# A change to a kernel

A Trainium2 kernel in Tile for eight cores. Each change is traced through the code before it is run; then its result is given, and at the end why.

## The inputs

From the reference program:

~~~python
kernel_name = 'mk_conv_seq_d2_conv_nchw64_dc40f8'
~~~

The reference program's inputs, by name, type and shape, before any split over the cores:

~~~text
x: bfloat16 [4, 64, 80, 80]
L0_conv_mask: bfloat16 [1, 1, 80, 80]
L1_conv_mask: bfloat16 [1, 1, 80, 80]
~~~

## The kernel

This version passes the check below.

~~~python
import numpy as np
import concourse.bass as bass
import concourse.tile as tile
from concourse import mybir
BF = mybir.dt.bfloat16
F32 = mybir.dt.float32
ACTF = mybir.ActivationFunctionType
ALU = mybir.AluOpType
AX = mybir.AxisListType
PSUM = bass.MemoryType.PSUM
W = 41
M0 = 42
FL = 1856
NT = 13
SC = 10.0
ESC = 1e-4
GRP = [list(range(8))]
def input_shard_spec():
    return {"x": ("core_a", None, None, None)}
def _tables():
    ident = np.eye(128, dtype=np.float32)
    offs = [dy * W + dx for dy in (-1, 0, 1) for dx in (-1, 0, 1)]
    band = np.zeros((3, 128, 128), np.float32)
    for k in (-1, 0, 1):
        for m in range(128):
            for d in offs:
                r = m + d - 128 * k
                if 0 <= r < 128:
                    band[k + 1, r, m] = 1.0
    valid = np.zeros((128, 14), np.float32)
    for t in range(14):
        for p in range(128):
            l = 128 * t + p
            y, x = divmod(l, W)
            valid[p, t] = 0.0 if (y < 40 and x < 40) else -30000.0
    flag = np.ones((8, 128), np.float32)
    flag[3] = 0.0
    flag[7] = 0.0
    return ident, band, valid, flag
def kernel(tc, ins, outs):
    nc = tc.nc
    x = ins["x"]
    out = outs[0]
    ident_np, band_np, valid_np, flag_np = _tables()
    cst = np.concatenate([ident_np, band_np[0], band_np[1], band_np[2], np.full((128, 128), 0.125, np.float32), valid_np], axis=1)
    d_cst = nc.inline_tensor(cst.astype(np.float32))
    d_flag = nc.inline_tensor(flag_np.reshape(8 * 128, 1))
    pid = nc.partition_id()
    q = pid % 4
    g4 = nc.s_assert_within((pid // 4) * 4, 0, 4)
    with tc.tile_pool(name="const", bufs=1) as cp, \
         tc.tile_pool(name="big", bufs=2) as bp, \
         tc.tile_pool(name="img", bufs=1) as ip, \
         tc.tile_pool(name="small", bufs=2) as sp, \
         tc.tile_pool(name="pg", bufs=3, space=PSUM) as pg, \
         tc.tile_pool(name="po", bufs=1, space=PSUM) as po, \
         tc.tile_pool(name="pm", bufs=2, space=PSUM) as pm:
        C = cp.tile([128, 654], F32, name="C")
        nc.gpsimd.dma_start(C[:], d_cst[:])
        flag = cp.tile([128, 1], F32, name="flag")
        nc.gpsimd.dma_start(flag[:], d_flag[bass.ds(pid * 128, 128), :])
        identF = C[:, 0:128]
        bandF = [C[:, 128 * (k + 1):128 * (k + 2)] for k in range(3)]
        eighth = C[:, 512:640]
        vbias = C[:, 640:654]
        identB = cp.tile([128, 128], BF, name="identB")
        nc.vector.tensor_copy(identB[:], identF)
        ones32 = cp.tile([128, 32], BF, name="ones32")
        nc.vector.memset(ones32[:], 1.0)
        half = cp.tile([128, 14], F32, name="half")
        nc.vector.memset(half[:], 0.5)
        def rows41(ap, r0, n):
            return ap[:, M0 + W * r0: M0 + W * (r0 + n)].rearrange("p (a b) -> p a b", b=W)
        def unit(PB, u):
            Fa = bp.tile([128, FL], BF, name="Fa")
            Fb = bp.tile([128, FL], BF, name="Fb")
            Fc = bp.tile([67, FL], BF, name="Fc")
            Fd = bp.tile([67, FL], BF, name="Fd")
            f = PB[1][0:64]
            nc.gpsimd.memset(Fa[64:128, FL - 64:FL], 0.0)
            nc.gpsimd.memset(Fb[64:128, FL - 64:FL], 0.0)
            nc.gpsimd.memset(Fc[64:67, :], 0.0)
            nc.gpsimd.memset(Fd[64:67, :], 0.0)
            nc.sync.dma_start(Fa[0:64, :], f)
            nc.sync.dma_start(Fa[64:128, 0:FL - 1], PB[1][0:64, 1:FL])
            nc.sync.dma_start(Fb[0:64, :], f)
            nc.sync.dma_start(Fb[64:128, 0:FL - W], PB[1][0:64, W:FL])
            nc.sync.dma_start(Fc[0:64, :], f)
            nc.sync.dma_start(Fd[0:64, :], f)
            bT = bp.tile([128, 14, 2, 128], BF, name="bT")
            for v in (1, 0):
                for h in range(2):
                    pt = pm.tile([128, 8, 128], BF, name="pt", tag="pm")
                    lo, hi = 8 * h, min(14, 8 * h + 8)
                    for t in range(lo, hi):
                        nc.tensor.transpose(pt[:, t - lo, :], PB[v][:, M0 + 128 * t:M0 + 128 * t + 128], identB[:])
                    nc.vector.tensor_copy(bT[:, lo:hi, v, :], pt[:, 0:hi - lo, :])
            C2 = sp.tile([128, 16], F32, name="C2")
            nc.vector.memset(C2[:], 0.0)
            sq = sp.tile([128, 14, 64], F32, name="sq")
            nc.vector.tensor_tensor(sq[:], bT[:, :, 1, 0:64], bT[:, :, 1, 0:64], op=ALU.mult)
            nc.vector.reduce_sum(C2[:, 1:15], sq[:], axis=AX.X)
            pn = pm.tile([128, 512], F32, name="pn", tag="pm")
            for k in range(3):
                nc.tensor.matmul(pn[:, 0:14], bandF[k], C2[:, k:k + 14], start=(k == 0), stop=(k == 2))
            n2 = sp.tile([128, 14], F32, name="n2")
            nc.vector.tensor_scalar(n2[:], pn[:, 0:14], ESC * ESC, None, op0=ALU.max)
            xn = sp.tile([128, 14], F32, name="xn")
            nc.gpsimd.tensor_tensor(xn[:], n2[:], half[:], op=ALU.pow)
            sl = sp.tile([128, 14], F32, name="sl")
            nc.vector.reciprocal(sl[:], xn[:])
            nc.vector.tensor_scalar(sl[:], sl[:], SC, None, op0=ALU.mult)
            xhl = sp.tile([128, 28], BF, name="xhl")
            nc.vector.tensor_copy(xhl[:, 0:14], xn[:])
            nc.vector.tensor_tensor(xhl[:, 14:28], xn[:], xhl[:, 0:14], op=ALU.subtract)
            xp = pm.tile([28, 1024], BF, name="xp", tag="pm")
            nc.tensor.transpose(xp[:, 0:128], xhl[:], identB[:])
            xr = sp.tile([28, 2, 128], BF, name="xr")
            nc.vector.tensor_copy(xr[:, 0, :], xp[:, 0:128])
            nc.vector.tensor_scalar(xr[:, 1, :], xp[:, 0:128], -1.0, None, op0=ALU.mult)
            o = M0 + 42
            L = FL - o
            for row, (lo, sgn, T) in enumerate([(0, 0, Fc), (0, 0, Fc), (14, 0, Fc)]):
                nc.scalar.dma_start(T[64 + row:65 + row, o:o + 1664], xr[lo:lo + 13, 0, :])
            for row, lo in enumerate([0, 14, 0]):
                nc.scalar.dma_start(Fd[64 + row:65 + row, o:o + 1664], xr[lo:lo + 13, 1, :])
                nc.scalar.dma_start(Fd[64 + row:65 + row, o + 1664:FL], xr[lo + 13:lo + 14, 1, 0:FL - o - 1664])
            A = bp.tile([128, 13, 12, 42], BF, name="A")
            nc.gpsimd.memset(A[:, :, 0, :], 0.0)
            nc.gpsimd.memset(A[:, :, :, 0:1], 0.0)
            nc.gpsimd.memset(A[:, :, :, 41:42], 0.0)
            def mv(F, K, off):
                a = F[0:K, bass.ds(q * 410 + (M0 + off), 451)]
                return a.rearrange("p (a b) -> p a b", b=W)[:, :, 0:40]
            Zp = pg.tile([128, 512], F32, name="Zp", tag="z", bufs=1)
            for t in range(NT):
                P = pg.tile([128, 512], F32, name="P")
                Pv = P[:, 0:440].rearrange("p (a b) -> p a b", b=40)
                for i, dy in enumerate((-1, 0, 1)):
                    off = dy * W - 1
                    nc.tensor.matmul(Pv, Fa[:, M0 + 128 * t + off:M0 + 128 * t + off + 128], mv(Fa, 128, off), start=(i == 0), stop=False)
                off = -W + 1
                nc.tensor.matmul(Pv, Fb[:, M0 + 128 * t + off:M0 + 128 * t + off + 128], mv(Fb, 128, off), start=False, stop=False)
                off = W + 1
                nc.tensor.matmul(Pv, Fc[:, M0 + 128 * t + off:M0 + 128 * t + off + 128], mv(Fd, 67, off), start=False, stop=True)
                nc.scalar.activation(A[:, t, 1:12, 1:41], Pv, ACTF.Exp, bias=vbias[:, t:t + 1], scale=sl[:, t:t + 1])
            for t in range(NT):
                gq = t % 4
                nc.tensor.matmul(Zp[32 * gq:32 * gq + 32, 0:440].rearrange("p (a b) -> p a b", b=40), ones32[:], A[:, t, 1:12, 1:41], start=(t < 4), stop=(t >= 9), skip_group_check=True)
            Zs = sp.tile([128, 440], F32, name="Zs")
            nc.vector.tensor_scalar(Zs[:], Zp[:, 0:440], 1e-20, None, op0=ALU.add)
            Zb = pm.tile([128, 512], F32, name="Zb", tag="pm")
            nc.tensor.matmul(Zb[:, 0:440], eighth, Zs[:], start=True, stop=True)
            R32 = sp.tile([128, 440], F32, name="R32")
            nc.vector.reciprocal(R32[:], Zb[:, 0:440])
            R = sp.tile([128, 11, 40], BF, name="R")
            nc.vector.tensor_copy(R[:].rearrange("p a b -> p (a b)"), R32[:])
            nc.vector.tensor_scalar(R[:, 10, :], R32[:, 400:440], flag[:, 0:1], None, op0=ALU.mult)
            for t in range(NT):
                nc.vector.tensor_tensor(A[:, t, 1:12, 1:41], A[:, t, 1:12, 1:41], R[:], op=ALU.mult)
            Af = A[:].rearrange("p t a b -> p t (a b)")
            B = bp.tile([128, 14, 462], BF, name="B", bufs=1)
            nc.gpsimd.memset(B[0:41, 0, :], 0.0)
            nc.gpsimd.memset(B[:, 13, :], 0.0)
            nc.sync.dma_start(B[41:128, 0:13, :], Af[0:87, :, 0:462])
            nc.sync.dma_start(B[0:41, 1:14, :], Af[87:128, :, 0:462])
            nc.vector.tensor_tensor(B[:, 0:13, :], B[:, 0:13, :], Af[:, :, 42:504], op=ALU.add)
            D = bp.tile([128, 14, 462], BF, name="D", bufs=1)
            nc.gpsimd.memset(D[0:1, 0, :], 0.0)
            nc.sync.dma_start(D[1:128, :, 1:462], B[0:127, :, 0:461])
            nc.sync.dma_start(D[0:1, 1:14, 1:462], B[127:128, 0:13, 0:461])
            nc.vector.tensor_tensor(D[:, :, 1:462], D[:, :, 1:462], B[:, :, 1:462], op=ALU.add)
            O = []
            for v in range(2):
                Ov = po.tile([128, 512], F32, name=f"O{v}")
                O.append(Ov)
                for t in range(14):
                    K = 128 if t < 13 else 17
                    nc.tensor.matmul(Ov[:, 0:451].rearrange("p (a b) -> p a b", b=W), bT[0:K, t, v, :], D[0:K, t, :].rearrange("p (a b) -> p a b", b=42)[:, :, 1:42], start=(t == 0), stop=(t == 13))
            return [o_[:, 0:451].rearrange("p (a b) -> p a b", b=W) for o_ in O]
        PBs = [[[ip.tile([128, FL], BF, name=f"PB{L}{b}{v}") for v in range(2)] for b in range(2)] for L in range(2)]
        for b in range(2):
            X = bp.tile([128, 40, 80], BF, name="X", bufs=1)
            nc.sync.dma_start(X[0:64], x[b, :, 0:80:2, :])
            nc.sync.dma_start(X[64:128], x[b, :, 1:80:2, :])
            for v in (1, 0):
                P_ = PBs[0][b][v]
                nc.gpsimd.memset(P_[:], 0.0)
                nc.vector.tensor_copy(rows41(P_[0:64], 0, 40)[:, :, (1 - v):(1 - v) + 40], X[0:64, :, (1 - v):80:2])
                nc.vector.tensor_copy(rows41(P_[64:128], 1, 40)[:, :, (1 - v):(1 - v) + 40], X[64:128, :, (1 - v):80:2])
        every = [ip.tile([128, 8, 902], BF, name=f"every{b}") for b in range(2)]
        for b in range(2):
            O = unit(PBs[0][b], b)
            PL = sp.tile([128, 2, 451], BF, name="PL")
            nc.vector.memset(PL[:], 0.0)
            for v in range(2):
                dst = PL[:, v, :].rearrange("p (a b) -> p a b", b=W)
                nc.vector.tensor_copy(dst[:, :, (1 - v):(1 - v) + 40], O[v][:, :, (1 - v):(1 - v) + 40])
            with tc.collective(replica_groups=GRP, shared_outs=[every[b][:]], sems=1) as cc:
                (recv,) = cc.sems
                inc = cc.remote_dma_broadcast_einops(every[b][:], PL[:].rearrange("p a b -> p (a b)"), remote_sem=recv, repeat="R p f -> S p R f")
                cc.wait_inc(recv, inc, acquire=[every[b][:]])
            for v in range(2):
                P_ = PBs[1][b][v]
                nc.gpsimd.memset(P_[:], 0.0)
                nc.sync.dma_start(P_[:, M0 + W:M0 + W + 1640].rearrange("p (a b) -> p a b", b=410), every[b][:, bass.ds(g4, 4), v * 451 + 41:v * 451 + 451])
                nc.sync.dma_start(P_[:, M0:M0 + W].unsqueeze(1), every[b][:, bass.ds(g4, 1), v * 451:v * 451 + 41])
                nc.vector.memset(P_[0:64, M0 + 40 * W:M0 + 41 * W], 0.0)
                nc.vector.memset(P_[64:128, M0:M0 + W], 0.0)
        ev2 = [e[:].rearrange("p r f -> p (r f)")[:, 0:7040].rearrange("p (r f) -> p r f", f=880) for e in every]
        for b in range(2):
            O = unit(PBs[1][b], 2 + b)
            Y = sp.tile([128, 11, 80], BF, name="Y")
            for v in range(2):
                nc.vector.tensor_copy(Y[:, :, (1 - v):80:2], O[v][:, :, (1 - v):(1 - v) + 40])
            with tc.collective(replica_groups=GRP, shared_outs=[ev2[b]], sems=1) as cc:
                (recv,) = cc.sems
                inc = cc.remote_dma_broadcast_einops(ev2[b], Y[:].rearrange("p a b -> p (a b)"), remote_sem=recv, repeat="R p f -> S p R f")
                cc.wait_inc(recv, inc, acquire=[ev2[b]])
            for r in range(8):
                bb, qq = 2 * (r // 4) + b, r % 4
                s = ev2[b][:, r, :].rearrange("p (a b) -> p a b", b=80)
                j0 = 0 if qq == 0 else 1
                j1 = 10 if qq == 3 else 11
                nc.sync.dma_start(out[bb, :, 20 * qq + 2 * j0:20 * qq + 2 * j1 - 1:2, :], s[0:64, j0:j1, :])
                nc.sync.dma_start(out[bb, :, 20 * qq + 1:20 * qq + 20:2, :], s[64:128, 1:11, :])
~~~

## The check

Each version is built for the chip and then run in the instruction-level simulator with its race detector on. The run must end, and the outputs must be finite and agree with the reference within bounds. A version can fail by a data race, a semaphore race, a deadlock, NaN or inf, wrong values, a read of memory that it has not written, or a refusal by the build. The simulator fills memory that was never written with NaN and refuses most reads of bytes that still belong to an earlier tile. Tile gives a tile its slot at its first write; tiles of one tag take their slots in the order in which the code first writes them, while other ready work may be reordered; a deadlock over slots is found when the kernel is built.

## Change 1, to the kernel above

~~~diff
--- before.py
+++ after.py
@@ -15,6 +15,8 @@
 SC = 10.0
 ESC = 1e-4
 GRP = [list(range(8))]
+CH = [(0, 3), (3, 6), (6, 9), (9, 11), (11, 13)]
+XO = M0 + 42
 def input_shard_spec():
     return {"x": ("core_a", None, None, None)}
 def _tables():
@@ -42,7 +44,7 @@
     x = ins["x"]
     out = outs[0]
     ident_np, band_np, valid_np, flag_np = _tables()
-    cst = np.concatenate([ident_np, band_np[0], band_np[1], band_np[2], np.full((128, 128), 0.125, np.float32), valid_np], axis=1)
+    cst = np.concatenate([ident_np, valid_np, band_np[0], band_np[1], band_np[2]], axis=1)
     d_cst = nc.inline_tensor(cst.astype(np.float32))
     d_flag = nc.inline_tensor(flag_np.reshape(8 * 128, 1))
     pid = nc.partition_id()
@@ -55,38 +57,61 @@
          tc.tile_pool(name="pg", bufs=3, space=PSUM) as pg, \
          tc.tile_pool(name="po", bufs=1, space=PSUM) as po, \
          tc.tile_pool(name="pm", bufs=2, space=PSUM) as pm:
-        C = cp.tile([128, 654], F32, name="C")
-        nc.gpsimd.dma_start(C[:], d_cst[:])
+        def rows41(ap, r0, n):
+            return ap[:, M0 + W * r0: M0 + W * (r0 + n)].rearrange("p (a b) -> p a b", b=W)
+        Xs = []
+        for b in range(2):
+            X = ip.tile([128, 40, 80], BF, name=f"X{b}")
+            nc.sync.dma_start(X[0:64], x[b, :, 0:80:2, :])
+            Xs.append(X)
+            nc.sync.dma_start(X[64:128], x[b, :, 1:80:2, :])
+        C = cp.tile([128, 526], F32, name="C")
+        nc.gpsimd.dma_start(C[:, 0:142], d_cst[:, 0:142])
+        nc.gpsimd.dma_start(C[:, 142:526], d_cst[:, 142:526])
         flag = cp.tile([128, 1], F32, name="flag")
         nc.gpsimd.dma_start(flag[:], d_flag[bass.ds(pid * 128, 128), :])
-        identF = C[:, 0:128]
-        bandF = [C[:, 128 * (k + 1):128 * (k + 2)] for k in range(3)]
-        eighth = C[:, 512:640]
-        vbias = C[:, 640:654]
+        vbias = C[:, 128:142]
+        bandF = [C[:, 142 + 128 * k:270 + 128 * k] for k in range(3)]
         identB = cp.tile([128, 128], BF, name="identB")
-        nc.vector.tensor_copy(identB[:], identF)
+        nc.vector.tensor_copy(identB[:], C[:, 0:128])
         ones32 = cp.tile([128, 32], BF, name="ones32")
         nc.vector.memset(ones32[:], 1.0)
-        half = cp.tile([128, 14], F32, name="half")
-        nc.vector.memset(half[:], 0.5)
-        def rows41(ap, r0, n):
-            return ap[:, M0 + W * r0: M0 + W * (r0 + n)].rearrange("p (a b) -> p a b", b=W)
-        def unit(PB, u):
+        eighth = cp.tile([128, 128], BF, name="eighth")
+        nc.vector.memset(eighth[:], 0.125)
+        As = [ip.tile([128, 13, 12, 42], BF, name=f"A{b}") for b in range(2)]
+        Bs = [ip.tile([128, 14, 462], BF, name=f"B{b}") for b in range(2)]
+        Ds = [ip.tile([128, 14, 462], BF, name=f"D{b}") for b in range(2)]
+        for b in range(2):
+            nc.gpsimd.memset(As[b][:, :, 0, :], 0.0)
+            nc.gpsimd.memset(As[b][:, :, :, 0:1], 0.0)
+            nc.gpsimd.memset(As[b][:, :, :, 41:42], 0.0)
+            nc.gpsimd.memset(Bs[b][:, 13, :], 0.0)
+        def new_PB(b):
+            PB = [ip.tile([128, FL], BF, name=f"PB{b}{v}") for v in range(2)]
+            for v in range(2):
+                P_ = PB[v]
+                nc.gpsimd.memset(P_[:, 0:M0 + W], 0.0)
+                nc.gpsimd.memset(P_[:, M0 + 40 * W:FL], 0.0)
+                c = 40 if v == 1 else 0
+                nc.gpsimd.memset(rows41(P_[:], 0, 41)[:, :, c:c + 1], 0.0)
+            return PB
+        def prep(PB):
+            s = {}
             Fa = bp.tile([128, FL], BF, name="Fa")
             Fb = bp.tile([128, FL], BF, name="Fb")
             Fc = bp.tile([67, FL], BF, name="Fc")
-            Fd = bp.tile([67, FL], BF, name="Fd")
+            Fd = bp.tile([67, 451], BF, name="Fd")
             f = PB[1][0:64]
-            nc.gpsimd.memset(Fa[64:128, FL - 64:FL], 0.0)
-            nc.gpsimd.memset(Fb[64:128, FL - 64:FL], 0.0)
-            nc.gpsimd.memset(Fc[64:67, :], 0.0)
-            nc.gpsimd.memset(Fd[64:67, :], 0.0)
-            nc.sync.dma_start(Fa[0:64, :], f)
+            nc.gpsimd.memset(Fa[64:128, FL - 2:FL], 0.0)
+            nc.gpsimd.memset(Fb[64:128, FL - 42:FL], 0.0)
+            nc.gpsimd.memset(Fc[64:67, 0:XO], 0.0)
+            nc.gpsimd.memset(Fc[64:67, XO + 1664:FL], 0.0)
+            nc.vector.tensor_copy(Fa[0:64, :], f)
             nc.sync.dma_start(Fa[64:128, 0:FL - 1], PB[1][0:64, 1:FL])
-            nc.sync.dma_start(Fb[0:64, :], f)
+            nc.vector.tensor_copy(Fb[0:64, :], f)
             nc.sync.dma_start(Fb[64:128, 0:FL - W], PB[1][0:64, W:FL])
-            nc.sync.dma_start(Fc[0:64, :], f)
-            nc.sync.dma_start(Fd[0:64, :], f)
+            nc.vector.tensor_copy(Fc[0:64, :], f)
+            nc.sync.dma_start(Fd[0:64, :], PB[1][0:64, bass.ds(q * 410 + XO, 451)])
             bT = bp.tile([128, 14, 2, 128], BF, name="bT")
             for v in (1, 0):
                 for h in range(2):
@@ -94,133 +119,171 @@
                     lo, hi = 8 * h, min(14, 8 * h + 8)
                     for t in range(lo, hi):
                         nc.tensor.transpose(pt[:, t - lo, :], PB[v][:, M0 + 128 * t:M0 + 128 * t + 128], identB[:])
-                    nc.vector.tensor_copy(bT[:, lo:hi, v, :], pt[:, 0:hi - lo, :])
-            C2 = sp.tile([128, 16], F32, name="C2")
-            nc.vector.memset(C2[:], 0.0)
-            sq = sp.tile([128, 14, 64], F32, name="sq")
-            nc.vector.tensor_tensor(sq[:], bT[:, :, 1, 0:64], bT[:, :, 1, 0:64], op=ALU.mult)
-            nc.vector.reduce_sum(C2[:, 1:15], sq[:], axis=AX.X)
-            pn = pm.tile([128, 512], F32, name="pn", tag="pm")
-            for k in range(3):
-                nc.tensor.matmul(pn[:, 0:14], bandF[k], C2[:, k:k + 14], start=(k == 0), stop=(k == 2))
-            n2 = sp.tile([128, 14], F32, name="n2")
-            nc.vector.tensor_scalar(n2[:], pn[:, 0:14], ESC * ESC, None, op0=ALU.max)
-            xn = sp.tile([128, 14], F32, name="xn")
-            nc.gpsimd.tensor_tensor(xn[:], n2[:], half[:], op=ALU.pow)
-            sl = sp.tile([128, 14], F32, name="sl")
-            nc.vector.reciprocal(sl[:], xn[:])
-            nc.vector.tensor_scalar(sl[:], sl[:], SC, None, op0=ALU.mult)
-            xhl = sp.tile([128, 28], BF, name="xhl")
-            nc.vector.tensor_copy(xhl[:, 0:14], xn[:])
-            nc.vector.tensor_tensor(xhl[:, 14:28], xn[:], xhl[:, 0:14], op=ALU.subtract)
-            xp = pm.tile([28, 1024], BF, name="xp", tag="pm")
-            nc.tensor.transpose(xp[:, 0:128], xhl[:], identB[:])
-            xr = sp.tile([28, 2, 128], BF, name="xr")
-            nc.vector.tensor_copy(xr[:, 0, :], xp[:, 0:128])
-            nc.vector.tensor_scalar(xr[:, 1, :], xp[:, 0:128], -1.0, None, op0=ALU.mult)
-            o = M0 + 42
-            L = FL - o
-            for row, (lo, sgn, T) in enumerate([(0, 0, Fc), (0, 0, Fc), (14, 0, Fc)]):
-                nc.scalar.dma_start(T[64 + row:65 + row, o:o + 1664], xr[lo:lo + 13, 0, :])
-            for row, lo in enumerate([0, 14, 0]):
-                nc.scalar.dma_start(Fd[64 + row:65 + row, o:o + 1664], xr[lo:lo + 13, 1, :])
-                nc.scalar.dma_start(Fd[64 + row:65 + row, o + 1664:FL], xr[lo + 13:lo + 14, 1, 0:FL - o - 1664])
-            A = bp.tile([128, 13, 12, 42], BF, name="A")
-            nc.gpsimd.memset(A[:, :, 0, :], 0.0)
-            nc.gpsimd.memset(A[:, :, :, 0:1], 0.0)
-            nc.gpsimd.memset(A[:, :, :, 41:42], 0.0)
-            def mv(F, K, off):
-                a = F[0:K, bass.ds(q * 410 + (M0 + off), 451)]
+                    if h == 0:
+                        nc.vector.tensor_copy(bT[:, lo:hi, v, :], pt[:, 0:hi - lo, :])
+                    else:
+                        nc.scalar.copy(bT[:, lo:hi, v, :], pt[:, 0:hi - lo, :])
+                if v == 1:
+                    C2 = sp.tile([128, 16], F32, name="C2")
+                    nc.vector.memset(C2[:], 0.0)
+                    sq = sp.tile([128, 14, 64], F32, name="sq")
+                    nc.vector.tensor_tensor(sq[:], bT[:, :, 1, 0:64], bT[:, :, 1, 0:64], op=ALU.mult)
+                    nc.vector.reduce_sum(C2[:, 1:15], sq[:], axis=AX.X)
+                    pn = pm.tile([128, 512], F32, name="pn", tag="pm")
+                    for k in range(3):
+                        nc.tensor.matmul(pn[:, 0:14], bandF[k], C2[:, k:k + 14], start=(k == 0), stop=(k == 2))
+                    n2 = sp.tile([128, 14], F32, name="n2")
+                    nc.vector.tensor_scalar(n2[:], pn[:, 0:14], ESC * ESC, None, op0=ALU.max)
+                    xn = sp.tile([128, 14], F32, name="xn")
+                    nc.scalar.activation(xn[:], n2[:], ACTF.Ln)
+                    nc.scalar.activation(xn[:], xn[:], ACTF.Exp, scale=0.5)
+                    rx = sp.tile([128, 14], F32, name="rx")
+                    nc.vector.reciprocal(rx[:], xn[:])
+                    nc.vector.tensor_tensor(rx[:], rx[:], n2[:], op=ALU.mult)
+                    nc.vector.tensor_tensor(xn[:], xn[:], rx[:], op=ALU.add)
+                    nc.vector.tensor_scalar(xn[:], xn[:], 0.5, None, op0=ALU.mult)
+                    sl = sp.tile([128, 14], F32, name="sl")
+                    nc.vector.reciprocal(sl[:], xn[:])
+                    nc.vector.tensor_scalar(sl[:], sl[:], SC, None, op0=ALU.mult)
+                    xhl = sp.tile([128, 28], BF, name="xhl")
+                    nc.vector.tensor_copy(xhl[:, 0:14], xn[:])
+                    nc.vector.tensor_tensor(xhl[:, 14:28], xn[:], xhl[:, 0:14], op=ALU.subtract)
+                    xp = pm.tile([28, 1024], BF, name="xp", tag="pm")
+                    nc.tensor.transpose(xp[:, 0:128], xhl[:], identB[:])
+                    xr = sp.tile([28, 2, 128], BF, name="xr")
+                    nc.vector.tensor_copy(xr[:, 0, :], xp[:, 0:128])
+                    nc.vector.tensor_scalar(xr[:, 1, :], xp[:, 0:128], -1.0, None, op0=ALU.mult)
+                    for row, lo in enumerate([0, 0, 14]):
+                        nc.scalar.dma_start(Fc[64 + row:65 + row, XO:XO + 1664], xr[lo:lo + 13, 0, :])
+                    Xn = sp.tile([67, 1792], BF, name="Xn")
+                    for row, lo in enumerate([0, 14, 0]):
+                        nc.scalar.dma_start(Xn[64 + row:65 + row, :], xr[lo:lo + 14, 1, :])
+                    nc.scalar.dma_start(Fd[64:67, :], Xn[64:67, bass.ds(q * 410, 451)])
+            s.update(Fa=Fa, Fb=Fb, Fc=Fc, Fd=Fd, bT=bT, sl=sl)
+            return s
+        def gram(s, A):
+            Fa, Fb, Fc, Fd, sl = s["Fa"], s["Fb"], s["Fc"], s["Fd"], s["sl"]
+            def mv(F, off):
+                a = F[:, bass.ds(q * 410 + (M0 + off), 451)]
                 return a.rearrange("p (a b) -> p a b", b=W)[:, :, 0:40]
-            Zp = pg.tile([128, 512], F32, name="Zp", tag="z", bufs=1)
             for t in range(NT):
                 P = pg.tile([128, 512], F32, name="P")
                 Pv = P[:, 0:440].rearrange("p (a b) -> p a b", b=40)
                 for i, dy in enumerate((-1, 0, 1)):
                     off = dy * W - 1
-                    nc.tensor.matmul(Pv, Fa[:, M0 + 128 * t + off:M0 + 128 * t + off + 128], mv(Fa, 128, off), start=(i == 0), stop=False)
+                    nc.tensor.matmul(Pv, Fa[:, M0 + 128 * t + off:M0 + 128 * t + off + 128], mv(Fa, off), start=(i == 0), stop=False)
                 off = -W + 1
-                nc.tensor.matmul(Pv, Fb[:, M0 + 128 * t + off:M0 + 128 * t + off + 128], mv(Fb, 128, off), start=False, stop=False)
-                off = W + 1
-                nc.tensor.matmul(Pv, Fc[:, M0 + 128 * t + off:M0 + 128 * t + off + 128], mv(Fd, 67, off), start=False, stop=True)
+                nc.tensor.matmul(Pv, Fb[:, M0 + 128 * t + off:M0 + 128 * t + off + 128], mv(Fb, off), start=False, stop=False)
+                nc.tensor.matmul(Pv, Fc[:, XO + 128 * t:XO + 128 * t + 128], Fd[:].rearrange("p (a b) -> p a b", b=W)[:, :, 0:40], start=False, stop=True)
                 nc.scalar.activation(A[:, t, 1:12, 1:41], Pv, ACTF.Exp, bias=vbias[:, t:t + 1], scale=sl[:, t:t + 1])
+        def norm(s, A, B, D):
+            Zp = pg.tile([128, 512], F32, name="Zp", tag="z", bufs=1)
             for t in range(NT):
                 gq = t % 4
                 nc.tensor.matmul(Zp[32 * gq:32 * gq + 32, 0:440].rearrange("p (a b) -> p a b", b=40), ones32[:], A[:, t, 1:12, 1:41], start=(t < 4), stop=(t >= 9), skip_group_check=True)
-            Zs = sp.tile([128, 440], F32, name="Zs")
-            nc.vector.tensor_scalar(Zs[:], Zp[:, 0:440], 1e-20, None, op0=ALU.add)
+            Zh = sp.tile([128, 440], BF, name="Zh")
+            Zl = sp.tile([128, 440], BF, name="Zl")
+            nc.vector.tensor_scalar(Zh[:], Zp[:, 0:440], 1e-20, None, op0=ALU.add)
+            nc.vector.scalar_tensor_tensor(Zl[:], Zp[:, 0:440], 1e-20, Zh[:], op0=ALU.add, op1=ALU.subtract)
             Zb = pm.tile([128, 512], F32, name="Zb", tag="pm")
-            nc.tensor.matmul(Zb[:, 0:440], eighth, Zs[:], start=True, stop=True)
-            R32 = sp.tile([128, 440], F32, name="R32")
-            nc.vector.reciprocal(R32[:], Zb[:, 0:440])
+            nc.tensor.matmul(Zb[:, 0:440], eighth[:], Zh[:], start=True, stop=False)
+            nc.tensor.matmul(Zb[:, 0:440], eighth[:], Zl[:], start=False, stop=True)
             R = sp.tile([128, 11, 40], BF, name="R")
-            nc.vector.tensor_copy(R[:].rearrange("p a b -> p (a b)"), R32[:])
-            nc.vector.tensor_scalar(R[:, 10, :], R32[:, 400:440], flag[:, 0:1], None, op0=ALU.mult)
-            for t in range(NT):
-                nc.vector.tensor_tensor(A[:, t, 1:12, 1:41], A[:, t, 1:12, 1:41], R[:], op=ALU.mult)
+            with nc.allow_low_precision("softmax normaliser in bf16 like the weights"):
+                nc.vector.reciprocal(R[:].rearrange("p a b -> p (a b)"), Zb[:, 0:440])
+            nc.vector.tensor_scalar(R[:, 10, :], R[:, 10, :], flag[:, 0:1], None, op0=ALU.mult)
             Af = A[:].rearrange("p t a b -> p t (a b)")
-            B = bp.tile([128, 14, 462], BF, name="B", bufs=1)
             nc.gpsimd.memset(B[0:41, 0, :], 0.0)
-            nc.gpsimd.memset(B[:, 13, :], 0.0)
-            nc.sync.dma_start(B[41:128, 0:13, :], Af[0:87, :, 0:462])
-            nc.sync.dma_start(B[0:41, 1:14, :], Af[87:128, :, 0:462])
-            nc.vector.tensor_tensor(B[:, 0:13, :], B[:, 0:13, :], Af[:, :, 42:504], op=ALU.add)
-            D = bp.tile([128, 14, 462], BF, name="D", bufs=1)
             nc.gpsimd.memset(D[0:1, 0, :], 0.0)
-            nc.sync.dma_start(D[1:128, :, 1:462], B[0:127, :, 0:461])
-            nc.sync.dma_start(D[0:1, 1:14, 1:462], B[127:128, 0:13, 0:461])
-            nc.vector.tensor_tensor(D[:, :, 1:462], D[:, :, 1:462], B[:, :, 1:462], op=ALU.add)
-            O = []
-            for v in range(2):
-                Ov = po.tile([128, 512], F32, name=f"O{v}")
-                O.append(Ov)
-                for t in range(14):
-                    K = 128 if t < 13 else 17
-                    nc.tensor.matmul(Ov[:, 0:451].rearrange("p (a b) -> p a b", b=W), bT[0:K, t, v, :], D[0:K, t, :].rearrange("p (a b) -> p a b", b=42)[:, :, 1:42], start=(t == 0), stop=(t == 13))
+            for (t0, t1) in CH:
+                for t in range(t0, t1):
+                    nc.vector.tensor_tensor(A[:, t, 1:12, 1:41], A[:, t, 1:12, 1:41], R[:], op=ALU.mult)
+                nc.sync.dma_start(B[41:128, t0:t1, :], Af[0:87, t0:t1, 0:462])
+                nc.sync.dma_start(B[0:41, t0 + 1:t1 + 1, :], Af[87:128, t0:t1, 0:462])
+            for (t0, t1) in CH:
+                nc.vector.tensor_tensor(B[:, t0:t1, :], B[:, t0:t1, :], Af[:, t0:t1, 42:504], op=ALU.add)
+                e1 = 14 if t1 == 13 else t1
+                nc.sync.dma_start(D[1:128, t0:e1, 1:462], B[0:127, t0:e1, 0:461])
+                nc.sync.dma_start(D[0:1, t0 + 1:t1 + 1, 1:462], B[127:128, t0:t1, 0:461])
+            for (t0, t1) in CH:
+                e1 = 14 if t1 == 13 else t1
+                nc.vector.tensor_tensor(D[:, t0:e1, 1:462], D[:, t0:e1, 1:462], B[:, t0:e1, 1:462], op=ALU.add)
+        def gemm2(s, D):
+            bT = s["bT"]
+            O = [po.tile([128, 512], F32, name=f"O{v}") for v in range(2)]
+            for t in range(14):
+                K = 128 if t < 13 else 17
+                for v in range(2):
+                    nc.tensor.matmul(O[v][:, 0:451].rearrange("p (a b) -> p a b", b=W), bT[0:K, t, v, :], D[0:K, t, :].rearrange("p (a b) -> p a b", b=42)[:, :, 1:42], start=(t == 0), stop=(t == 13))
             return [o_[:, 0:451].rearrange("p (a b) -> p a b", b=W) for o_ in O]
-        PBs = [[[ip.tile([128, FL], BF, name=f"PB{L}{b}{v}") for v in range(2)] for b in range(2)] for L in range(2)]
+        every = [ip.tile([128, 8, 902], BF, name=f"every{b}") for b in range(1)] * 2
+        PLs = [ip.tile([128, 2, 451], BF, name=f"PL{b}") for b in range(2)]
         for b in range(2):
-            X = bp.tile([128, 40, 80], BF, name="X", bufs=1)
-            nc.sync.dma_start(X[0:64], x[b, :, 0:80:2, :])
-            nc.sync.dma_start(X[64:128], x[b, :, 1:80:2, :])
-            for v in (1, 0):
-                P_ = PBs[0][b][v]
-                nc.gpsimd.memset(P_[:], 0.0)
-                nc.vector.tensor_copy(rows41(P_[0:64], 0, 40)[:, :, (1 - v):(1 - v) + 40], X[0:64, :, (1 - v):80:2])
-                nc.vector.tensor_copy(rows41(P_[64:128], 1, 40)[:, :, (1 - v):(1 - v) + 40], X[64:128, :, (1 - v):80:2])
-        every = [ip.tile([128, 8, 902], BF, name=f"every{b}") for b in range(2)]
-        for b in range(2):
-            O = unit(PBs[0][b], b)
-            PL = sp.tile([128, 2, 451], BF, name="PL")
-            nc.vector.memset(PL[:], 0.0)
+            nc.gpsimd.memset(PLs[b][:], 0.0)
+        def exch(O, b):
+            PL = PLs[b]
             for v in range(2):
                 dst = PL[:, v, :].rearrange("p (a b) -> p a b", b=W)
-                nc.vector.tensor_copy(dst[:, :, (1 - v):(1 - v) + 40], O[v][:, :, (1 - v):(1 - v) + 40])
+                nc.scalar.copy(dst[:, :, (1 - v):(1 - v) + 40], O[v][:, :, (1 - v):(1 - v) + 40])
             with tc.collective(replica_groups=GRP, shared_outs=[every[b][:]], sems=1) as cc:
                 (recv,) = cc.sems
                 inc = cc.remote_dma_broadcast_einops(every[b][:], PL[:].rearrange("p a b -> p (a b)"), remote_sem=recv, repeat="R p f -> S p R f")
                 cc.wait_inc(recv, inc, acquire=[every[b][:]])
-            for v in range(2):
-                P_ = PBs[1][b][v]
-                nc.gpsimd.memset(P_[:], 0.0)
+            PB = new_PB(b)
+            for v in (1, 0):
+                P_ = PB[v]
                 nc.sync.dma_start(P_[:, M0 + W:M0 + W + 1640].rearrange("p (a b) -> p a b", b=410), every[b][:, bass.ds(g4, 4), v * 451 + 41:v * 451 + 451])
                 nc.sync.dma_start(P_[:, M0:M0 + W].unsqueeze(1), every[b][:, bass.ds(g4, 1), v * 451:v * 451 + 41])
                 nc.vector.memset(P_[0:64, M0 + 40 * W:M0 + 41 * W], 0.0)
                 nc.vector.memset(P_[64:128, M0:M0 + W], 0.0)
-        ev2 = [e[:].rearrange("p r f -> p (r f)")[:, 0:7040].rearrange("p (r f) -> p r f", f=880) for e in every]
-        for b in range(2):
-            O = unit(PBs[1][b], 2 + b)
+            return PB
+        def final(O, b):
             Y = sp.tile([128, 11, 80], BF, name="Y")
             for v in range(2):
-                nc.vector.tensor_copy(Y[:, :, (1 - v):80:2], O[v][:, :, (1 - v):(1 - v) + 40])
-            with tc.collective(replica_groups=GRP, shared_outs=[ev2[b]], sems=1) as cc:
+                nc.scalar.copy(Y[:, :, (1 - v):80:2], O[v][:, :, (1 - v):(1 - v) + 40])
+            ev2 = every[b][:].rearrange("p r f -> p (r f)")[:, 0:7040].rearrange("p (r f) -> p r f", f=880)
+            with tc.collective(replica_groups=GRP, shared_outs=[ev2], sems=1) as cc:
                 (recv,) = cc.sems
-                inc = cc.remote_dma_broadcast_einops(ev2[b], Y[:].rearrange("p a b -> p (a b)"), remote_sem=recv, repeat="R p f -> S p R f")
-                cc.wait_inc(recv, inc, acquire=[ev2[b]])
+                inc = cc.remote_dma_broadcast_einops(ev2, Y[:].rearrange("p a b -> p (a b)"), remote_sem=recv, repeat="R p f -> S p R f")
+                cc.wait_inc(recv, inc, acquire=[ev2])
             for r in range(8):
                 bb, qq = 2 * (r // 4) + b, r % 4
-                s = ev2[b][:, r, :].rearrange("p (a b) -> p a b", b=80)
+                s = ev2[:, r, :].rearrange("p (a b) -> p a b", b=80)
                 j0 = 0 if qq == 0 else 1
                 j1 = 10 if qq == 3 else 11
                 nc.sync.dma_start(out[bb, :, 20 * qq + 2 * j0:20 * qq + 2 * j1 - 1:2, :], s[0:64, j0:j1, :])
                 nc.sync.dma_start(out[bb, :, 20 * qq + 1:20 * qq + 20:2, :], s[64:128, 1:11, :])
+        def load(b):
+            PB = new_PB(b)
+            X = Xs[b]
+            for v in (1, 0):
+                P_ = PB[v]
+                e1 = nc.vector if b == 0 else nc.gpsimd
+                e1.tensor_copy(rows41(P_[0:64], 0, 40)[:, :, (1 - v):(1 - v) + 40], X[0:64, :, (1 - v):80:2])
+                if v == 1 and b == 0:
+                    nc.scalar.copy(rows41(P_[64:128], 1, 40)[:, :, (1 - v):(1 - v) + 40], X[64:128, :, (1 - v):80:2])
+                else:
+                    nc.gpsimd.tensor_copy(rows41(P_[64:128], 1, 40)[:, :, (1 - v):(1 - v) + 40], X[64:128, :, (1 - v):80:2])
+            return PB
+        PB = load(0)
+        s0 = prep(PB)
+        PB = load(1)
+        gram(s0, As[0])
+        s1 = prep(PB)
+        norm(s0, As[0], Bs[0], Ds[0])
+        O = gemm2(s0, Ds[0])
+        PB0 = exch(O, 0)
+        gram(s1, As[1])
+        norm(s1, As[1], Bs[1], Ds[1])
+        s0 = prep(PB0)
+        O = gemm2(s1, Ds[1])
+        PB1 = exch(O, 1)
+        gram(s0, As[0])
+        s1 = prep(PB1)
+        norm(s0, As[0], Bs[0], Ds[0])
+        O = gemm2(s0, Ds[0])
+        final(O, 0)
+        gram(s1, As[1])
+        norm(s1, As[1], Bs[1], Ds[1])
+        O = gemm2(s1, Ds[1])
+        final(O, 1)
~~~

### Trace

1. The hunks, in order.
   - Globals `CH` and `XO` (= 84) are added.
   - `cst` drops the 0.125 block and becomes identity, `valid`, then three bands: 526 columns, loaded by two DMAs.
   - The X loads move early, into `ip` tiles `X0` and `X1`. `eighth` becomes a bf16 memset.
   - A, B and D become persistent `ip` tiles, two each, with pads cleared once.
   - `new_PB` clears only the borders. The four `PB{b}{v}` tags serve both layers.
   - `prep` shrinks Fd to 451 columns, adds `Xn`, and replaces the pow by Ln, Exp and a Newton step. Some copies move to ScalarE.
   - `norm` uses a bf16 pair Zh/Zl and works in chunks. `gemm2` interleaves O0 and O1.
   - `every` is one tile listed twice. PL is persistent.
   - The units are software-pipelined.

2. Constants. 128 + 14 + 384 = 526, so `vbias = C[:, 128:142]` is `valid`. `bandF[k]` spans 142+128k to 270+128k, with last end 526. The DMAs cover 0:142 and 142:526. The names `identF` and `half` have no reader left. This closes.

3. Space. Bytes per partition:
   - `ip`: X 12800, A 26208, B 25872, D 25872, every 14432, PL 3608, PB 14848; total 123640.
   - `bp`: (3·3712 + 902 + 7168)·2 = 38412.
   - `sp`: about 12.4 KB·2 = 24.8 KB.
   - `cp`: about 2.7 KB.

   The sum is near 190 KB. The Trainium skill's SBUF page gives about 208 KiB usable, which is 212992 bytes. PSUM holds P in 3 banks, z in 1, O0 and O1 in 2, and pm in 2: exactly 8.

4. Does `new_PB` leave a byte unwritten? It clears 0:83 and 1682:1856, and over rows 0 to 40 column 40 for v=1 or column 0 for v=0.
   - In `load`, partitions 0:64 get rows 0..39 (42 to 1681) and partitions 64:128 get rows 1..40 (83 to 1722), at columns 0..39 for v=1 and 1..40 for v=0. Row 0 of the upper half lies inside 0:83; row 40 of the lower half lies inside 1682:1856. Every byte has a writer.
   - In `exch`, DMAs fill 83:1723 and 42:83, and the two vector memsets restore the zero rows.

5. Fa, Fb and Fc.
   - `Fa[64:128, 0:FL - 1]` ends before 1855, and the memset covers 1854:1856.
   - The Fb DMA ends before 1815, and the memset starts at 1814.
   - Fc rows 64..66 are zero in 0:84 and 1748:1856, with norms in 84:1748. The last stationary read is 84+1536 to 1748.

   Overlapping writes go to the same tile, so Tile's tracking orders them. No read lacks a writer.

6. Fd. The old moving slice began at q·410 + 42 + 42. The new DMA reads `bass.ds(q * 410 + XO, 451)`, the same start; at q=3 it ends at 1765, below 1856.
   - Old Fd norm rows had flat norm index 0 at column 84. So the new row must be flat norms from q·410, which is `Xn[64:67, bass.ds(q * 410, 451)]`.
   - At q=3 that ends at 1681, below 1792. The three Xn row DMAs each write all 1792 elements.
   - Partitions 0..63 of Xn are unwritten but not read.
   - Row pairing is Fc (hi, hi, lo) against negated (hi, lo, hi), the same three products as before.

7. Norms. n2 is clamped to at least 1e-8, so Ln is finite and `Exp` with scale 0.5 gives a positive root. Then x = (x0 + n2/x0)/2: `rx` becomes n2/x0, is added, then halved. A ScalarE table error near 1e-5 is squared away, leaving fp32-level error. No NaN source appears.

8. New engine placements.
   - `nc.scalar.copy` reads bf16 or fp32 PSUM and writes SBUF; the PSUM page of the Trainium skill allows ScalarE any read dtype at element alignment.
   - The new gpsimd copies in `load` touch only SBUF.
   - `scalar_tensor_tensor` has one PSUM tensor (Zp) and one SBUF tensor (Zh), so the limit of one PSUM input for VectorE holds.
   - Both `eighth` and Zh/Zl are bf16, so matmul dtypes match. The direct bf16 reciprocal sits inside `allow_low_precision`.

9. Normaliser. Zh + Zl carries about 16 bits. Each Z partial is repeated on 32 partitions, so 0.125 gives 4Z as before. The Zb group is start=True then start=False in one bank. R rounds once to bf16, and the flag multiply by 0 or 1 on row 10 is exact.

10. Persistent A. Row 0 and columns 0 and 41 are cleared once. `gram` rewrites `[1:12, 1:41]`, and the R multiply is limited to that same interior. The second layer finds the borders still zero.

11. Chunked B.
    - First chunk 0..3: DMAs write `B[41:128, 0:3]` and `B[0:41, 1:4]`; the memset writes `B[0:41, 0]`.
    - Middle chunk 6..9: `B[0:41, 6]` came from chunk 3..6, issued in the earlier loop.
    - Last chunk 11..13 writes `B[0:41, 12:14]`.

    All DMAs to B precede all adds in program order. Could the second layer see stale B[:, 13]? Partitions 0:41 are rewritten by the last chunk, and 41:128 stay at the one-time zero because the add ends at 13. This closes.

12. Chunked D. D copies for a chunk follow that chunk's B add, so they take summed values. With t1=13, e1=14 carries slice 13. Partition 0 of slice t comes from B[127, t−1], and slice 0 from the memset. The D add is a separate later loop, so D[0:1, t0] from the previous chunk is traced first. Column 0 outside partition 0 of slice 0 stays unwritten, but `[:, :, 1:42]` never reads flat column 0.

13. Slot rotation.
    - The third `prep` reuses s0's Fa and bT; `gram(s0)` and `gemm2(s0)` are already traced. The fourth follows `gram(s1)` and `gemm2(s1)`.
    - PB00 and PB01 are rewritten in `exch(O, 0)`, after all readers in the first `prep`; PB1v likewise after the second.
    - O0 and O1 are drained by `exch` or `final` before each next `gemm2`.
    - pm tiles are each consumed before the second successor is traced.

    No later tile is needed to free an earlier one, so no cycle.

14. Is one `every` for both images a race? Order is exch 0, PB loads, exch 1, PB loads, final 0, output DMAs, final 1. Each collective declares the same tile in `shared_outs`, and the earlier local reads precede it in program order. Collectives send ready signals that peers wait for. The kernel before the change already reused this memory between layers under that handshake. All eight cores issue the four collectives in one order, so a ready signal depends only on earlier work. The handshake's internals are not printed, so some doubt remains.

15. PL and Y. Each PL is cleared once and written by one `exch`; its pad column stays zero. Y gets even columns from v=1 and odd from v=0, all 80 of them. The output DMAs keep their indices with the `ev2` view of 7040 elements.

16. Weighing. No step ended in a fault. The riskiest new access is the second broadcast into the single `every` while a peer may still copy the first into its PB tiles; `shared_outs=[every[b][:]]` with the ready signals closes it. The next risk is builder acceptance of the register-offset DMA on the scalar queue, whose bounds hold. The forecast is a pass.

Verdict before the run: it passes the check (chance of passing: 79 in 100).

### Result

The version passed the check.

## Why change 1 passed

A near version produced NaN or inf:

~~~text
concourse.bass_interp.WorkerFailure: Worker process crashed during simulation: 4 (exit code 1), 8 (exit code 1)
Worker 4 raised bass_rust.NonfiniteError: R_478 has 5120 nonfinite elements, 100%
(The other workers' errors are in this exception's `raised`, and on stderr.)
~~~

From that version to this one:

~~~diff
--- before.py
+++ after.py
@@ -86,7 +86,5 @@
             nc.gpsimd.memset(As[b][:, :, :, 0:1], 0.0)
             nc.gpsimd.memset(As[b][:, :, :, 41:42], 0.0)
-            nc.gpsimd.memset(Bs[b][0:41, 0, :], 0.0)
             nc.gpsimd.memset(Bs[b][:, 13, :], 0.0)
-            nc.gpsimd.memset(Ds[b][0:1, 0, :], 0.0)
         def new_PB(b):
             PB = [ip.tile([128, FL], BF, name=f"PB{b}{v}") for v in range(2)]
@@ -187,5 +185,5 @@
             Zl = sp.tile([128, 440], BF, name="Zl")
             nc.vector.tensor_scalar(Zh[:], Zp[:, 0:440], 1e-20, None, op0=ALU.add)
-            nc.vector.tensor_tensor(Zl[:], Zp[:, 0:440], Zh[:], op=ALU.subtract)
+            nc.vector.scalar_tensor_tensor(Zl[:], Zp[:, 0:440], 1e-20, Zh[:], op0=ALU.add, op1=ALU.subtract)
             Zb = pm.tile([128, 512], F32, name="Zb", tag="pm")
             nc.tensor.matmul(Zb[:, 0:440], eighth[:], Zh[:], start=True, stop=False)
@@ -196,4 +194,6 @@
             nc.vector.tensor_scalar(R[:, 10, :], R[:, 10, :], flag[:, 0:1], None, op0=ALU.mult)
             Af = A[:].rearrange("p t a b -> p t (a b)")
+            nc.gpsimd.memset(B[0:41, 0, :], 0.0)
+            nc.gpsimd.memset(D[0:1, 0, :], 0.0)
             for (t0, t1) in CH:
                 for t in range(t0, t1):
~~~

The weakest place is the split normaliser in `norm`. `Zh` holds the bf16 sum plus `1e-20`. `Zl` must be the remainder of that same floored sum, and `scalar_tensor_tensor(Zl[:], Zp[:, 0:440], 1e-20, Zh[:], op0=ALU.add, op1=ALU.subtract)` makes it so. Where `Zp` vanishes, the two matmuls still give about 128 · 0.125 · 1e-20 = 1.6e-19. The reciprocal is then near 6.25e18, finite in bf16, and a zero flag makes it 0.

In the near version `Zl` is `Zp - Zh`. With `Zp` zero or far below 1e-20, `Zl` rounds to `-Zh`, the floor cancels, `Zb` is 0 and the reciprocal is inf. Then `R[:, 10, :]`, which the flag multiply reads, is inf.

The message fits: 5120 = 128 · 40, exactly row 10, and 100% of it is nonfinite. Workers 4 and 8 are likely cores 3 and 7, counted from one, where `flag[3]` and `flag[7]` are 0. For them row 10 is row 40 of the 40-row grid of even pixels, just outside it. Its own keys carry the -30000 bias of `valid`, so no exact match keeps its sum up and the sum can vanish.

The two moved memsets do not touch `R`. Cleared only once, `B[0:41, 0, :]` and `D[0:1, 0, :]` would hold the first layer's sums when the second layer adds to them: a separate fault of wrong values, which this message does not show.

The rule comes from code and message: a floor that the high part takes must also be in what the low part subtracts from. The kernel before the change was protected by one fp32 `Zs`.

On a chip. No chip run of this version is shown, and a pass in the simulator leaves that open.

The trace in hindsight. Step 1 is false in one clause: A, B and D do not all have their "pads cleared once", since `norm` clears `B[0:41, 0, :]` and `D[0:1, 0, :]` in every call, which the in-place adds need. The result agrees with the forecast, but the deciding place, step 9, was closed on precision ("carries about 16 bits") and on the flag multiply being "exact". Neither asks whether `R` is finite before a zero flag multiplies it; the floor's survival through `Zh` and `Zl` was not tested. Step 7 sought a NaN source in the norms only. Step 16 ranked the reused `every` as riskiest, and the near run failed elsewhere.

Recounted and correct: 123640 and 38412 bytes, the 1765 and 1681 ends, and the 4Z scale. Step 14 rested on a handshake whose internals are not printed; the pass settles that for the simulator only.

To carry over. When an fp32 value with an added floor is split into bf16 high and low parts, put in an input of zero and check that the parts still sum to the floor. Do so above all where a reciprocal follows and a zero mask multiplies the result.
